# A change to a kernel

A Trainium2 kernel in Tile. Each change is traced through the code before it is run; then its result is given, and at the end why.

## The inputs

From the reference program:

~~~python
kernel_name = 'mk_adaln_ffn_d1_seqx_r4_4a0a41'
~~~

The reference program's inputs, by name, type and shape:

~~~text
x: float32 [2, 1024, 256]
cond_1024: float32 [2, 256]
L0_cond_Wx: float32 [256, 256]
L0_cond_Wh: float32 [256, 256]
L0_cond_b: float32 [256]
L0_ffn_gate_w: float32 [8, 256]
L0_ffn_wg: float32 [8, 1024, 256]
L0_ffn_wu: float32 [8, 1024, 256]
L0_ffn_wd: float32 [8, 256, 1024]
~~~

## The kernel

This version passes the check below. Parts that the changes do not touch are left out, as marked.

~~~python
from contextlib import ExitStack
import concourse.bass as bass
import concourse.tile as tile
from concourse import mybir
from concourse.bass import ds
from concourse._compat import with_exitstack
F32 = mybir.dt.float32
F32R = mybir.dt.float32r
F16 = mybir.dt.float16
I32 = mybir.dt.int32
U32 = mybir.dt.uint32
AF = mybir.ActivationFunctionType
ALU = mybir.AluOpType
AX = mybir.AxisListType
PSUM = bass.MemoryType.PSUM
DRAM = bass.MemoryType.DRAM
P = 128
D = 256
NT = 2048
L = 16
R = 16
E = 8
FF = 1024
NIC = FF // P
SPE = NT // P
MT = 4
CAPS = (640, 608, 544, 480, 480, 480)
FIRST = 2
TAIL = 2
ROW = D + E
S0 = 8
S16 = 28
GRP = 4
NA = 8
ET = 2
TOL = 2.0**-18
# ... lines 37 to 39 left out
    def __init__(self, tc, engine):
        self.tc, self.engine = tc, engine
    def __getattr__(self, name):
        f = getattr(self.engine, name)
        return lambda *a, **k: self.tc.keep_in_program_order(f(*a, **k))
@with_exitstack
def rnn_moe(ctx, tc, xT, xrows, h0T, Wx, Wh, b, gw, W, out):
    nc = tc.nc
    pe = tc.keep_in_program_order
    vec, act, pool = (InOrder(tc, e) for e in (nc.vector, nc.scalar, nc.gpsimd))
    cst = ctx.enter_context(tc.tile_pool(name="cst", bufs=1))
    dram = ctx.enter_context(tc.tile_pool(name="dram", bufs=1, space=DRAM))
    ov = ctx.enter_context(tc.tile_pool(name="ov", bufs=1))
    wctx = ctx.enter_context(ExitStack())
    rows_d = dram.tile([NT, ROW], F32, name="rows_d")
    rows_e = dram.tile([NA * P, ROW], F32, name="rows_e")
    ig = cst.tile([P, 2, P + E], F32, name="ig")
    ident = cst.tile([P, P], F32, name="ident")
    iota_i = cst.tile([P, P], I32, name="iota_i")
    iota_f = cst.tile([P, P], F32, name="iota_f")
    part_i = cst.tile([P, R], I32, name="part_i")
    tokp1 = cst.tile([P, R], F32, name="tokp1")
    tok16 = cst.tile([P, R, 2], F16, name="tok16")
    iota16 = cst.tile([P, P], F16, name="iota16")
    trash = cst.tile([P, E * SPE // MT, MT], F32, name="trash").rearrange("p a b -> p (a b)")
    trash_i = cst.tile([P, E * SPE // MT, MT], I32, name="trash_i")
    upper = cst.tile([P, P], F16, name="upper")
    ones16 = cst.tile([P, P], F16, name="ones16")
    base = cst.tile([P, E], F16, name="base")
    keyc = cst.tile([P, E], F32, name="keyc")
    most = cst.tile([P, E, SPE], F32, name="most")
# ... lines 71 to 91 left out
    def thresholds():
        pool.tensor_scalar(most, iota_f[:, 0:SPE].unsqueeze(1).to_broadcast([P, E, SPE]), float(P), None, ALU.mult)
        caps = CAPS + (MT * P,) * FIRST
        for cap in dict.fromkeys(caps):
            k, n, full = caps.index(cap), caps.count(cap), cap // P
            pool.memset(most[:, k : k + n, 0:full], 2.0**20)
            if cap % P:
                pool.memset(most[:, k : k + n, full : full + 1], float(cap))
    pl = Pools()
    def open_pools(c):
        pl.wpool = c.enter_context(tc.tile_pool(name="wpool", bufs=2))
        pl.rawp = c.enter_context(tc.tile_pool(name="rawp", bufs=3))
        pl.hidp = c.enter_context(tc.tile_pool(name="hidp", bufs=4))
        pl.gp = c.enter_context(tc.tile_pool(name="gp", bufs=13))
        pl.pgu = c.enter_context(tc.tile_pool(name="pgu", bufs=4, space=PSUM))
        pl.ptp = c.enter_context(tc.tile_pool(name="ptp", bufs=2, space=PSUM))
        pl.py = c.enter_context(tc.tile_pool(name="py", bufs=1, space=PSUM))
    def open_late_pools(c):
        pl.yp = c.enter_context(tc.tile_pool(name="yp", bufs=4))
        pl.exp_ = c.enter_context(tc.tile_pool(name="extra", bufs=2))
    open_pools(wctx)
    rt = wctx.enter_context(tc.tile_pool(name="rt", bufs=2))
    def pgu_tile():
        return pl.pgu.tile([P, 512], F32, name="pgu_t", tag="pgu")
    def ptr_tile():
        return pl.ptp.tile([P, 512], F32, name="ptr", tag="ptr")
    def y_tile(i):
        return pl.py.tile([P, 512], F32, name=f"yb{i}")
    def raw_tile():
        return pl.rawp.tile([P, 2048], F32, name="raw", tag="raw")
    def split_tiles():
        t = {}
        for nm in ("gu_g", "gu_u"):
            t[nm] = [pl.wpool.tile([P, 2, FF], F32R, name=f"{nm}{i}", tag=f"{nm}{i}") for i in range(2)]
        t["d"] = [pl.wpool.tile([P, NIC, D], F32R, name=f"wd{i}", tag=f"wd{i}") for i in range(2)]
        return t
    def flat(t):
        return t.rearrange("p a c -> p (a c)")
    NAMES = ("gu_g", "gu_u", "d")
    def split_piece(t, raws, n):
        c, o = n // 2, n % 2 * 1024
        hi, lo = (flat(v)[:, o : o + 1024] for v in t[NAMES[c]])
        raw = raws[c][:, o : o + 1024]
        act.copy(hi, raw)
        return lambda: vec.tensor_tensor(lo, raw, hi.bitcast(F32), ALU.subtract)
    inv = cst.tile([P, P], F32, name="inv")
    gidx = cst.tile([P, P], I32, name="gidx")
    sidx = cst.tile([P, P], I32, name="sidx")
    flags = cst.tile([P, 3], F32, name="flags")
    flags_i = cst.tile([P, 3], I32, name="flags_i")
    inv_e = cst.tile([P, ET], F32, name="inv_e")
    def gather_index(gi, v):
        vec.tensor_scalar(gi, v, -1.0, 0.0, ALU.add, ALU.max)
    def scatter_index(si, v, e_):
        vec.scalar_tensor_tensor(e_, v, 0.0, trash[:, 0 : v.shape[1]], ALU.is_equal, ALU.mult)
        vec.scalar_tensor_tensor(si, v, -1.0, e_, ALU.add, ALU.add)
# ... lines 148 to 152 left out
    pl.xp = wctx.enter_context(tc.tile_pool(name="xp", bufs=2))
    def token_parts(pool, n):
        return [pool.tile([P, 2, n * P], F32R, name=f"{nm}{n}") for nm in ("xhi", "xlo")]
    def transpose_tokens(x, tiles, which, ks, pt=None):
        n = len(ks) * len(which) * P
        pt = ptr_tile()[:, 0:n] if pt is None else pt[:, 0:n]
        pt = pt.rearrange("p (k i c) -> p k i c", k=len(ks), i=len(which))
        for m, k in enumerate(ks):
            for j, i in enumerate(which):
                pe(nc.tensor.transpose(pt[:, m, j, :], tiles[i][:, k * (P + E) : k * (P + E) + P], ident))
        c = slice(which[0] * P, (which[-1] + 1) * P)
        kk = slice(ks[0], ks[-1] + 1)
        pf = pt.rearrange("p k i c -> p k (i c)")
        hi, lo = (t[:, kk, c] for t in x)
        act.copy(hi, pf)
        vec.tensor_tensor(lo, pf, hi.bitcast(F32), ALU.subtract)
    c1 = wctx.enter_context(ExitStack())
    rp = c1.enter_context(tc.tile_pool(name="rp", bufs=1))
    hp = c1.enter_context(tc.tile_pool(name="hp", bufs=3))
    rows2 = ov.tile([P, GRP * ROW], F32, name="rows2")
    wx = rp.tile([P, 2, D], F32, name="wx")
    wh = rp.tile([P, 2, D], F32, name="wh")
    bs = rp.tile([P, 2], F32, name="bs")
    h0 = rp.tile([P, 2, 2], F32, name="h0")
    zl = cst.tile([P, P], F32, name="zl")
    warm = rt.tile([P, 1], F32, name="warm")
    vec.memset(zl, 0.0)
    def load_x(eng, a, c):
        for k in range(2):
            eng.dma_start(xs[k][:, a:c], xT[k * P : (k + 1) * P, a:c])
# ... lines 183 to 196 left out
    def start_output():
        nc.sync.dma_start(out[0:NT, :], xrows)
        nc.sync.dma_start(out[NT : NT + MT * P, :], xrows[0 : MT * P, :])
    wh16 = rp.tile([P, 2, D], F16, name="wh16")
    wxs = [rp.tile([P, 2, D], F32R, name=f"wx{i}") for i in range(2)]
# ... lines 202 to 205 left out
    xw = [
        pl.hidp.tile([P, 512], F32R, name=nm, tag=nm).bitcast(F32).rearrange("p (j i t) -> p j i t", j=2, i=2)
        for nm in ("hh", "hl")
        for _ in range(4)
    ]
    acc = [[pgu_tile()[:, 0:P] for j in range(2)] for a in range(2)]
    pos_ps = y_tile(0)[:, 0 : (GRP + 1) * E].rearrange("p (i e) -> p i e", e=E)
    inv_ps = y_tile(1)[:, 0:P]
    def fl(t):
        return t.rearrange("p b q -> p (b q)")
    def bq(t):
        return t.rearrange("p (b q) -> p b q", b=2)
    for _ in range(2):
# ... lines 219 to 222 left out
    def x_first(i):
        r = S0 + i
        pt = ptr_tile()[:, 0 : 2 * P].rearrange("p (j t) -> p j t", j=2)
        for j in range(2):
            for k in range(2):
                pe(nc.tensor.matmul(pt[:, j, :], lhsT=wx[:, k, j * P : (j + 1) * P], rhs=xs[k][:, r * P : (r + 1) * P], start=(k == 0), stop=(k == 1)))
        vec.tensor_tensor(xw[r // 2][:, :, i, :], pt, bs.unsqueeze(2).to_broadcast([P, 2, P]), ALU.add)
    def x_split(n, k, eng, low=pool):
        m = order[n]
        hi, lo = (t[:, k, :] for t in xparts[n % 2])
        x = xs[k][:, m * 2 * P : (m + 1) * 2 * P]
        (act.copy if eng is act else eng.tensor_copy)(hi, x)
        low.tensor_tensor(lo, x, hi.bitcast(F32), ALU.subtract)
    def x_product(n, j):
        m = order[n]
        pt = ptr_tile()[:, 0 : 2 * P]
        ops = [(wxs[a][:, k, j * P : (j + 1) * P], xparts[n % 2][c][:, k, :]) for k in range(2) for a, c in ((0, 0), (1, 0), (0, 1))]
        for i, (l, r) in enumerate(ops):
            pe(nc.tensor.matmul(pt, lhsT=l, rhs=r, start=(i == 0), stop=(i == len(ops) - 1)))
        return pt
    def x_store(n, j, pt):
        vec.tensor_scalar(xw[order[n]][:, j].rearrange("p i t -> p (i t)"), pt, bs[:, j : j + 1], None, ALU.add)
    def seed(s, fresh=None):
        sh = 3 - s // L
        r = s % L
        for j in range(2):
            to = bq(acc[s % 2][j])[:, :, sh:64]
            if j == 1 and fresh is not None:
                vec.tensor_scalar(to, bq(fresh[:, r % 2 * P : (r % 2 + 1) * P])[:, :, 0 : 64 - sh], bs[:, j : j + 1], None, ALU.add)
            else:
                copy = act.copy if j == 1 and s >= 50 else vec.tensor_copy
                copy(to, bq(xw[r // 2][:, j, r % 2, :])[:, :, 0 : 64 - sh])
    early_tiles, late_tiles = [], []
    NO = len(CAPS)
    NS = -(-max(CAPS) // P)
    valid = ov.tile([P, E, SPE], F32, name="valid")
    key = ov.tile([P, E], F32, name="key")
    cnt = ov.tile([P, E], F32, name="cnt")
    ohk = ov.tile([P, E, E], F32, name="ohk")
    place = ov.tile([P, E, E], F32, name="place")
    rk = ov.tile([P, E], F32, name="rk")
    eid = ov.tile([P, E], F32, name="eid")
    eid_i = ov.tile([P, E], I32, name="eid_i")
    slot5 = ov.tile([P, NO, NS, E], F32, name="slot5")
    slots = ov.tile([P, NO * NS], F32, name="slots")
    gi5 = ov.tile([P, NO * NS], I32, name="gi5")
    si5 = ov.tile([P, NO * NS], I32, name="si5")
    gap = ov.tile([P, 1], F32, name="gap")
    eq = ov.tile([P, NO * NS], F32, name="eq")
    sel = ov.tile([P, R, E], F16, name="sel")
    hot_space = spare[1].bitcast(F16)
    groups = []
    for g in range(R // GRP):
        o = (g % 2) * 4 * GRP * P
        gr = {"r0": g * GRP, "n": GRP}
# ... lines 278 to 281 left out
    def route_tile(gr, r):
        i = r - gr["r0"]
        if i == 0:
            gr["mx"] = rt.tile([P, gr["n"], 8], F32, name="mx")
            gr["mi"] = rt.tile([P, gr["n"], 8], U32, name="mi")
        pt = ptr_tile()[:, 0:ROW]
        for k in range(2):
            pe(nc.tensor.matmul(pt[:, k * P : (k + 1) * P + E], lhsT=hall[k][:, r, :], rhs=ig[:, k, :], start=(k == 0), stop=(k == 1), skip_group_check=True))
        act.copy(gr["rows"][:, i, :], pt)
    def route_max(gr, r):
        i = r - gr["r0"]
        lg = gr["rows"][:, i, P : P + E]
        vec.max(gr["mx"][:, i, :], lg)
        vec.max_index(gr["mi"][:, i, :], gr["mx"][:, i, :], lg)
    def route_choice(gr):
        n = gr["n"]
        gr["oh"] = oh = rt.tile([P, n, 2, E], F32, name="oh")
        vec.tensor_tensor(
            oh,
            iota_f[:, 0:E].unsqueeze(1).unsqueeze(1).to_broadcast([P, n, 2, E]),
            gr["mi"][:, :, 0:2].unsqueeze(3).to_broadcast([P, n, 2, E]),
            ALU.is_equal,
        )
        vec.tensor_tensor(sel[:, gr["r0"] : gr["r0"] + n, :], oh[:, :, 0, :], oh[:, :, 1, :], ALU.add)
        gr["dl"] = dl = rt.tile([P, n], F32, name="dl")
        vec.tensor_tensor(dl, gr["mx"][:, :, 1], gr["mx"][:, :, 0], ALU.subtract)
    def rows_out(gr, cs):
        a, b = gr["r0"] * P, (gr["r0"] + gr["n"]) * P
        to = rows_e if b <= NA * P else rows_d
        for o, e in cs:
            nc.sync.dma_start(to[a:b, o:e].rearrange("(i p) c -> p i c", p=P), gr["rows"][:, :, o:e])
    def early_rows(g, eng):
        a, b = g * GRP * P, (g + 1) * GRP * P
        eng.dma_start(rows_d[a:b, :], rows_e[a:b, :])
    def route_exp(gr):
        gr["ex"] = rt.tile([P, gr["n"]], F32, name="ex")
        act.activation(gr["ex"], gr["dl"], AF.Exp)
    def route_position(gr):
        n, r0 = gr["n"], gr["r0"]
        w = n + 1
        ops = [(ones16, base.unsqueeze(1).to_broadcast([P, w, E]), pos_ps), (upper, sel[:, r0 : r0 + n, :], pos_ps[:, 0:n, :])]
        for r in range(r0 + n):
            m = max(0, r - r0 + 1)
            ops.append((ones16, sel[:, r : r + 1, :].to_broadcast([P, w - m, E]), pos_ps[:, m:w, :]))
        for m, (l, x, o) in enumerate(ops):
            pe(nc.tensor.matmul(
                o.rearrange("p i e -> p (i e)"), lhsT=l, rhs=x,
                start=(m == 0), stop=(m == len(ops) - 1), skip_group_check=True))
    def route_code(gr, between=iter(())):
        n = gr["n"]
        rows = route_rows(gr, between)
        tmp = rt.tile([P, n, 2, E], F32, name="tmp")
        next(rows)
        vec.tensor_tensor(tmp, gr["oh"], pos_ps[:, 0:n, :].unsqueeze(2).to_broadcast([P, n, 2, E]), ALU.mult)
        code = rt.tile([P, n, 2], F32, name="code")
        next(rows)
        vec.tensor_reduce(code, tmp, AX.X, ALU.add)
        next(rows)
        big = 1.5 * 2.0**23 * P
        vv = rt.tile([P, n, 2], F32, name="vv")
        vec.tensor_scalar(vv, code, 0.5 - P / 2, big, ALU.add, ALU.add)
        next(rows, None)
        gr["v"] = v = rt.tile([P, 2 * n, 2], F16, name="v")
        twice = lambda t: t.rearrange("p i c -> p (i c)").unsqueeze(2).to_broadcast([P, 2 * n, 2])
        vec.tensor_scalar(v, twice(vv), -big, 1.0 / P, ALU.add, ALU.mult)
        gr["m"] = m = rt.tile([P, 2 * n, 2], F16, name="m")
        next(rows, None)
        vec.scalar_tensor_tensor(m, v, -float(P), twice(code), ALU.mult, ALU.add)
        if gr["r0"] + n == NA:
            vec.tensor_scalar(gap, pos_ps[:, n, 0:1], -1.0 / P, float(ET), ALU.mult, ALU.add)
            vec.tensor_scalar(base[:, 0:1], gap, 0.0, None, ALU.max)
    def route_onehot(gr, part):
        n = gr["n"]
        sh = [P, 2 * n, P // 2, 2]
        pairs = lambda t: t.rearrange("p i (m t) -> p i m t", t=2)
        if part == 1:
            bv = gr["bv"].rearrange("p (i c) (m t) -> p i (c m) t", c=2, t=2)
            tok = tok16[:, gr["r0"] : gr["r0"] + n, :].unsqueeze(2).to_broadcast([P, n, P, 2])
            vec.tensor_tensor(bv, bv, tok, ALU.mult)
            return
        hot, x = ((gr["bv"], gr["v"]), None, (gr["am"], gr["m"]))[part]
        count = iota16.rearrange("p (m t) -> p m t", t=2).unsqueeze(1).to_broadcast(sh)
        vec.tensor_tensor(pairs(hot), count, x.unsqueeze(2).to_broadcast(sh), ALU.is_equal)
    def route_slots(gr, i):
        for c in range(2):
            first = gr["r0"] + i == 0 and c == 0
            last = gr["r0"] + i == R - 1 and c == 1
            pe(nc.tensor.matmul(inv_ps, lhsT=gr["am"][:, 2 * i + c, :], rhs=gr["bv"][:, 2 * i + c, :], start=first, stop=last, skip_group_check=True))
    def route_rows(gr, between):
        n, ex = gr["n"], gr["ex"]
        sm = rt.tile([P, n], F32, name="sm")
        vec.tensor_scalar(sm, ex, 1.0, None, ALU.add)
        yield
        pr = rt.tile([P, n, 2], F32, name="pr")
        vec.reciprocal(pr[:, :, 0], sm)
        yield
        vec.tensor_tensor(pr[:, :, 1], ex, pr[:, :, 0], ALU.mult)
        ohp = rt.tile([P, n, 2, E], F32, name="ohp")
        pool.tensor_tensor(ohp, gr["oh"], pr.unsqueeze(3).to_broadcast([P, n, 2, E]), ALU.mult)
        pool.tensor_tensor(gr["rows"][:, :, P : P + E], ohp[:, :, 0, :], ohp[:, :, 1, :], ALU.add)
        yield
        for f in between:
            f()
            yield
    def gather(idx, rows=rows_d):
        xg = pl.gp.tile([P, ROW], F32, name="xg")
        nc.gpsimd.indirect_dma_start(
            out=xg, out_offset=None, in_=rows[:, :],
            in_offset=bass.IndirectOffsetOnAxis(ap=idx, axis=0),
        )
        return xg
    def scatter(idx, y):
        return nc.gpsimd.indirect_dma_start(
            out=out[:, :], out_offset=bass.IndirectOffsetOnAxis(ap=idx, axis=0),
            in_=y, in_offset=None, compute_op=ALU.add,
        )
    def early_slots():
        gather_index(gidx[:, 0:ET], inv_ps[:, 0:ET])
        vec.tensor_copy(inv_e, inv_ps[:, 0:ET])
        eq_e = rt.tile([P, ET], F32, name="eq_e")
        scatter_index(sidx[:, 0:ET], inv_e, eq_e)
        early_tiles.extend(gather(gidx[:, i : i + 1], rows_e) for i in range(ET))
    x4 = token_parts(pl.xp, MT)
    def early_turn(i):
        transpose_tokens(x4, early_tiles, [i], [0, 1], pgu_tile())
    def all_slots():
        n = SPE * (FIRST - 1) + MT
        gather_index(gidx[:, ET:n], inv_ps[:, ET:n])
        vec.tensor_copy(inv, inv_ps)
        late_tiles.extend(gather(gidx[:, i : i + 1]) for i in range(ET, MT))
        vec.scalar_tensor_tensor(key, pos_ps[:, GRP, :], 8.0, keyc, ALU.mult, ALU.subtract)
        vec.scalar_tensor_tensor(cnt, iota_f[:, 0:E], -float(P * SPE), pos_ps[:, GRP, :], ALU.mult, ALU.add)
        scatter_index(sidx[:, ET:n], inv[:, ET:n], eq[:, 0 : n - ET])
    def expert_order():
        row = lambda t: t.unsqueeze(1).to_broadcast([P, E, E])
        col = lambda t: t.unsqueeze(2).to_broadcast([P, E, E])
        vec.tensor_tensor(place, row(key), col(key), ALU.is_gt)
        vec.tensor_reduce(rk, place, AX.X, ALU.add)
        vec.tensor_tensor(ohk, row(rk), col(iota_f[:, 0:E]), ALU.is_equal)
        yield
        vec.tensor_tensor(place, ohk, row(iota_f[:, 0:E]), ALU.mult)
        vec.tensor_reduce(eid, place, AX.X, ALU.add)
        vec.tensor_copy(eid_i, eid)
        yield
        vec.tensor_tensor(place, ohk, row(cnt), ALU.mult)
        vec.tensor_reduce(cnt, place, AX.X, ALU.add)
        vec.tensor_tensor(valid, cnt.unsqueeze(2).to_broadcast([P, E, SPE]), most, ALU.is_gt)
        yield
        sh = [P, NO, NS, E]
        of = inv.rearrange("p (e j) -> p j e", e=E)[:, 0:NS, :]
        vec.tensor_tensor(slot5, of.unsqueeze(1).to_broadcast(sh), ohk[:, 0:NO, :].unsqueeze(2).to_broadcast(sh), ALU.mult)
        vec.tensor_reduce(slots.rearrange("p (k j) -> p k j", k=NO), slot5, AX.X, ALU.add)
        yield
        sv = slots.rearrange("p (k j) -> p k j", k=NO)
        vec.scalar_tensor_tensor(sv, valid[:, 0:NO, 0:NS], 0.0, sv, ALU.is_equal, ALU.mult)
        gather_index(gi5, slots)
        scatter_index(si5, slots, eq)
        yield
        vec.tensor_reduce(flags[:, 1:2], valid, AX.XY, ALU.add)
    first_raws = [{}, {}]
    def first_load(e, c):
        first_raws[e][c] = raw_tile()
        nc.sync.dma_start(first_raws[e][c], W[e][:, c * 2048 : (c + 1) * 2048])
    def first_weights(c, o):
        hi, lo = (flat(v) for v in w_first[NAMES[c]])
        raw = first_raws[0][c]
        cc = slice(o, o + 512)
        if c == 0:
            pool.tensor_copy(hi[:, cc], raw[:, cc])
        else:
            act.copy(hi[:, cc], raw[:, cc])
        (pool if c == 0 else vec).tensor_tensor(lo[:, cc], raw[:, cc], hi[:, cc].bitcast(F32), ALU.subtract)
    df = ov.tile([P, 2, 2, 63], F32, name="df")
    def chunk_starts():
        for k in range(2):
            vec.tensor_tensor(df[:, k], inj[47][0][:, k, :, 1:64], bq(hall[k][:, L - 1, :])[:, :, 0:63], ALU.subtract)
    todo = {}
    def at(step, f, *args):
        todo.setdefault(step, []).append(lambda: f(*args))
    def run(step):
        for t in sorted(t for t in todo if t <= step):
            for f in todo.pop(t):
                f()
    for c in range(3):
        at(16 + c, first_load, 0, c)
        at(36 + 4 * c, first_load, 1, c)
        for o in range(4):
            at((22, 29, 37)[c] + 2 * o, first_weights, c, 512 * o)
    at(28, start_output)
    at(40, thresholds)
    for g, gr in enumerate(groups):
        for r in range(gr["r0"], gr["r0"] + gr["n"]):
            at(r + 49, route_tile, gr, r)
            at(max(61.1, r + 50) if g == 2 else min(r + 50, 64), route_max, gr, r)
    def group(g, choice, exp, position, rows, hot, slots):
        gr = groups[g]
        at(choice, route_choice, gr)
        at(exp, route_exp, gr)
        at(choice + 0.1, rows_out, gr, ((0, P), (P + E, ROW)))
        at(position, route_position, gr)
        at(position, route_code, gr, *rows)
        at(position, rows_out, gr, ((P, P + E),))
        for part, t in enumerate(hot):
            at(t, route_onehot, gr, part)
        for i in range(gr["n"]):
            at(slots, route_slots, gr, i)
    group(0, 53, 53.5, 54, (), (55, 55, 56), 57.5)
    group(1, 57, 57.5, 58, (), (59, 59, 59), 61)
    at(61, early_slots)
    group(2, 62, 62.5, 63, (), (), 66.6)
    at(64.12, route_onehot, groups[2], 0)
    group(3, 64, 64.1, 64.12, (iter([lambda p=p: route_onehot(groups[2], p) for p in (1, 2)]),), (65.3, 65.3, 65.3), 67.15)
    at(64.1, act.activation, warm, zl[:, 0:1], AF.Silu)
    at(64, early_turn, 0)
    at(64, early_turn, 1)
    at(56, early_rows, 0, nc.sync)
    at(64.9, early_rows, 1, act)
    at(67.15, all_slots)
    at(66.6, chunk_starts)
    inj = {}
    for s, q in ((15, 2), (31, 1), (47, 0)):
        t = (rp if q else ov).tile([P, 2, 2, 64], F16 if s + 1 < S16 else F32, name=f"inj{s}")
# ... lines 504 to 518 left out
    for s in range(S0, 64):
# ... lines 520 to 526 left out
        n, late = (s - S0 + 3) // 2, None
# ... lines 528 to 544 left out
        else:
            half = s + 1 < S16
            t = hp.tile([P, 2, 2, 64], F16 if half else F32, name="h16" if half else "h32")
# ... lines 548 to 567 left out
    okm = ov.tile([P, 1], F32, name="okm")
    okh = ov.tile([P, 1], F16, name="okh")
    def starts_flag(ps):
        pe(nc.tensor.matmul(ps, lhsT=ones16, rhs=okh, start=True, stop=True))
        vec.tensor_scalar(flags[:, 0:1], ps, P - 0.5, None, ALU.is_lt)
        vec.tensor_tensor(flags[:, 2:3], flags[:, 0:1], flags[:, 1:2], ALU.add)
        vec.tensor_copy(flags_i, flags)
    def starts_check():
        vec.tensor_tensor(df, df, df, ALU.mult)
        vec.tensor_scalar(df, df, TOL * TOL, None, ALU.is_le)
        vec.tensor_reduce(okm, df, AX.XYZ, ALU.min)
        vec.tensor_copy(okh, okm)
    def loop_tile(pool, rank, kth):
        hit = pool.tile([P, E, SPE], F32, name="hit")
        ht = pool.tile([P, SPE], F32, name="ht")
        hk = pool.tile([P, E], F32, name="hk")
        he = pool.tile([P, E, E], F32, name="he")
        oh = pool.tile([P, E], F32, name="ooh")
        oe = pool.tile([P, 1], F32, name="oe")
        oe_i = pool.tile([P, 1], I32, name="oe_i")
        oinv = pool.tile([P, 1], F32, name="oinv")
        oeq = pool.tile([P, 1], F32, name="oeq")
        gi = pool.tile([P, 1], I32, name="ogidx")
        si = pool.tile([P, 1], I32, name="osidx")
# ... lines 592 to 603 left out
        scatter_index(si, oinv, oeq)
        return gi, si, oe_i, oh
    with ExitStack() as c2:
        open_late_pools(c2)
        def products(lhs_rhs, pt=None, terms=((0, 0), (1, 0), (0, 1)), first=True):
            if pt is None:
                pt = pgu_tile()
            for i, j in terms:
                for n, (a, b) in enumerate(lhs_rhs):
                    pe(nc.tensor.matmul(
                        pt, lhsT=a[i], rhs=b[j],
                        start=(first and i + j + n == 0), stop=(j == 1 and n == len(lhs_rhs) - 1), skip_group_check=True))
            return pt
        def gated(pg, pu, between=lambda: None):
            g = pl.hidp.tile([P, 512], F32, name="g", bufs=2)[:, 0 : pg.shape[1]]
            act.activation(g, pg, AF.Silu)
            vec.tensor_tensor(g, g, pu, ALU.mult)
            between()
            return g
        def halves(src, space=None):
            n = src.shape[1]
            if space is None:
                hh = pl.hidp.tile([P, 512], F32R, name="hh")
                hl = pl.hidp.tile([P, 512], F32R, name="hl")[:, 0:n] if 2 * n > 512 else hh[:, n : 2 * n]
            else:
                hh, hl = space[:, 0:512], space[:, 512 : 512 + n]
            hh = hh[:, 0:n]
            act.copy(hh, src)
            vec.tensor_tensor(hl, src, hh.bitcast(F32), ALU.subtract)
            return hh, hl
        def pick(ts, k, c):
            return [t[:, k, c] for t in ts]
        class Job:
            def __init__(j, e=None, k=None, ids=None):
                j.e, j.k, j.ids = e, k, ids
                j.w, j.raws = None, {}
            def load(j, c):
                if c == 0:
                    if j.e is not None:
                        j.src = W[j.e]
                    else:
                        e = nc.values_load(j.ids, engines=[mybir.EngineType.SP], min_val=0, max_val=E - 1)
                        j.src = W[ds(e, 1)].rearrange("a p c -> p (a c)")
                j.raws[c] = raw_tile()
                nc.sync.dma_start(j.raws[c], j.src[:, c * 2048 : (c + 1) * 2048])
            def piece(j, n, after=None):
                if n == 0:
                    j.w = split_tiles()
                low = split_piece(j.w, j.raws, n)
                def rest():
                    low()
                    if after is not None and n % 2 == 1:
                        after.load(n // 2)
                return rest
        class Unit:
            def __init__(u, job, t0=0, cols=0, tiles=None, tab=None):
                u.job, u.tab, u.main = job, tab, cols > 0
                u.tiles = [] if tiles is None else tiles
                u.t0, u.cols, u.nt = t0, cols or P, max(1, -(-cols // P))
                u.width = [min(P, u.cols - i * P) for i in range(u.nt)]
                u.steps = NIC if u.main else 2
                u.hid, u.x, u.added = {}, None, []
                u.banks = lambda: [y_tile(i) for i in range(1 if u.nt <= 2 else 2)]
            def gather(u):
                if u.main:
                    e, k = u.job.e, u.job.k
                    o, gi, si = (e * SPE, gidx, sidx) if k is None else (k * NS, gi5, si5)
                    sl = [slice(o + i, o + i + 1) for i in range(u.t0, u.t0 + u.nt)]
                    u.idx = [si[:, c] for c in sl]
                    if not u.tiles:
                        u.tiles.extend(gather(gi[:, c]) for c in sl)
                    if k is None:
                        u.comb = [t[:, P + e : P + e + 1] for t in u.tiles]
                    return
                gi, si = u.tab[:2]
                u.idx = [si]
                u.tiles = [gather(gi)]
            def weigh(u, oh):
                t = pl.exp_.tile([P, MT, E], F32, name="cmt")
                for i, x in enumerate(u.tiles):
                    pe(nc.vector.tensor_tensor(t[:, i, :], x[:, P : P + E], oh, ALU.mult))
                cm = pl.exp_.tile([P, MT], F32, name="cm")
                pe(nc.vector.tensor_reduce(cm[:, 0 : u.nt], t[:, 0 : u.nt, :], AX.X, ALU.add))
                u.comb = [cm[:, i : i + 1] for i in range(u.nt)]
            def turn(u):
                if u.x is None:
                    u.x = token_parts(pl.xp, MT) if u.main else token_parts(pl.exp_, 1)
                if u.nt == 2:
                    transpose_tokens(u.x, u.tiles, range(2), [0, 1])
                elif u.nt == 1:
                    transpose_tokens(u.x, u.tiles, [0], [0, 1])
                else:
                    for k in range(2):
                        transpose_tokens(u.x, u.tiles, range(u.nt), [k])
                if not u.main:
                    u.weigh(u.tab[3])
                elif u.job.k is not None:
                    u.weigh(ohk[:, u.job.k, :])
            def front(u, s, between=None):
                w, x = u.job.w, u.x
                if u.main:
                    c = slice(s * P, (s + 1) * P)
                    n = u.cols
                    if 2 * n <= 512:
                        t = pgu_tile()
                        pt = [t[:, 0:n], t[:, n : 2 * n]]
                    else:
                        pt = [pgu_tile()[:, 0:n] for _ in range(2)]
                    pairs = [[(pick(w[nm], k, c), pick(x, k, slice(0, n))) for k in range(2)] for nm in NAMES[:2]]
                    if between is None:
                        pg, pu = (products(ab, p) for ab, p in zip(pairs, pt))
                    else:
                        pg, pu = (products(ab, p, ((0, 0), (1, 0)), ab is pairs[0]) for ab, p in zip(pairs, pt))
                        between()
                        for ab, p in zip(pairs, (pg, pu)):
                            products(ab, p, ((0, 1),))
                else:
                    c = slice(s * 512, (s + 1) * 512)
                    a = slice(0, P)
                    pg, pu = (products([(pick(x, k, a), pick(w[nm], k, c)) for k in range(2)]) for nm in NAMES[:2])
                u.hid[s] = pg, pu
            def gate(u, s, between=lambda: None):
                u.hid[s] = gated(*u.hid[s], between)
                if u.main:
                    space = None
                    if u is units[-1] and s >= TAIL + 2:
                        if s % 2 == 0:
                            u.space = pl.rawp.tile([P, 2048], F32R, name="hid", tag="raw")
                        space = u.space[:, s % 2 * 1024 : (s % 2 + 1) * 1024]
                    u.hid[s] = halves(u.hid[s], space)
            def middle(u, s):
                if not u.main:
                    pt = ptr_tile()
                    for i in range(4):
                        c = slice(i * P, (i + 1) * P)
                        pe(nc.tensor.transpose(pt[:, c], u.hid[s][:, c], ident))
                    u.hid[s] = halves(pt)
            def back(u, s, which=range(4), before_rows=lambda: None):
                if s == 0:
                    ys = [t.rearrange("p (m d) -> p m d", d=D) for t in u.banks()]
                    per = -(-u.nt // len(ys))
                    u.y = [(ys[i // per][:, i % per, :], i % per == 0) for i in range(u.nt)]
                h = u.hid[s]
                wd = u.job.w["d"]
                for i in range(u.nt if u.main else 4):
                    if i not in which:
                        continue
                    ic, m = (s, i) if u.main else (4 * s + i, 0)
                    yt, first = u.y[m]
                    w = u.width[m]
                    for n, (a, b) in enumerate(((0, 0), (0, 1), (1, 0))):
                        pe(nc.tensor.matmul(
                            yt[0:w, :], lhsT=h[a][:, i * P : i * P + w], rhs=wd[b][:, ic, :],
                            start=(ic == 0 and first and n == 0), stop=(ic == NIC - 1 and n == 2), skip_group_check=True))
                if s == u.steps - 1:
                    before_rows()
                    for i in range(u.nt):
                        if i not in which:
                            continue
                        w = u.width[i]
                        y = pl.yp.tile([P, D], F32, name="y")[0:w, :]
                        act.activation(y, u.y[i][0][0:w, :], AF.Copy, scale=u.comb[i][0:w, :])
                        ins = scatter(u.idx[i][0:w, :], y).ins
                        for o in u.added:
                            tc.declare_no_dep(ins, o, reason="a unit's tiles add to different rows")
                        u.added.append(ins)
        jobs = [Job(e=e) for e in range(FIRST)] + [Job(k=k, ids=eid_i[0:1, k : k + 1]) for k in range(NO)]
        units = [Unit(jobs[0], cols=ET * P, tiles=early_tiles), Unit(jobs[0], t0=ET, cols=(MT - ET) * P, tiles=late_tiles)]
        units[0].gather()
        units[0].banks = lambda: [pgu_tile()]
        jobs[0].w = w_first
        jobs[1].raws = first_raws[1]
        for i in range(2):
            units[i].x = [t[:, :, i * ET * P : (i + 1) * ET * P] for t in x4]
        units.append(Unit(jobs[1], cols=MT * P))
        for k, cap in enumerate(CAPS):
            cut = 2 * P if cap > MT * P else 0
            if cut:
                units.append(Unit(jobs[FIRST + k], cols=cut))
            units.append(Unit(jobs[FIRST + k], t0=cut // P, cols=cap - cut))
        units[-1].banks = lambda: [y_tile(0), ptr_tile(), y_tile(1), ptr_tile()]
        steps = [(i, s) for i, u in enumerate(units) for s in range(u.steps)]
        done = []
        split_at = {}
        for j in range(len(jobs) - 1):
            two = sum(u.job is jobs[j] for u in units) > 1
            for n, m in enumerate((2, 3, 4, 6, 7) if not two else (5, 7, 10, 11, 12, 15) if j == 0 else (3, 4, 7, 10, 12, 15)):
                split_at[j, m] = j + 1, n
            if not two:
                split_at[j + 1, 0] = j + 1, 5
        order_ops = expert_order()
        run(64)
        for n in range(len(steps)):
            i, s = steps[n]
            u = units[i]
            j = jobs.index(u.job)
            m = s + (NIC if i and units[i - 1].job is u.job else 0)
            if n == 0:
                run(64.1)
            u.front(s, (lambda: run(64.12)) if n == 0 else None)
            run(64 + n + 0.15)
            low = []
            if (j, m) in split_at:
                to, p = split_at.pop((j, m))
                u.gate(s, lambda: low.append(jobs[to].piece(p, jobs[to + 1] if to + 1 < len(jobs) else None)))
            else:
                u.gate(s)
            for f in low:
                f()
            done.append((u, s))
            run(64 + n + 0.3)
            if n in (4, 5, 6, 8, 10):
                next(order_ops)
            elif n == 16:
                starts_check()
            elif n == 20:
                next(order_ops, None)
                starts_flag(ptr_tile()[:, 0:1])
            if i == 0 and s == 6:
                units[1].gather()
                units[2].gather()
            elif i > 0 and s == 2 and i + 2 < len(units):
                units[i + 2].gather()
            if s == (6 if i == 0 else 5) and i + 1 < len(units):
                units[i + 1].turn()
            if 2 <= n < len(steps) - NIC + TAIL + 2:
                v, t = done[n - 2]
                v.back(t)
            run(64 + n + 0.6)
        assert not split_at
        for t, some in ((0, range(TAIL, NIC - 1)), (1, range(TAIL, NIC - 3)), (0, (NIC - 1,)), (1, range(NIC - 3, NIC))):
            for i in some:
                u.back(i, (t,))
# ... lines 837 to 842 left out
    with tc.If(special[0] > 0):
        more = nc.values_load(flags_i[0:1, 1:2], min_val=0, max_val=E * SPE)
        with tc.If(more > 0), ExitStack() as c3:
            open_pools(c3)
            open_late_pools(c3)
            kc = pl.exp_.tile([P, 1], F32, name="kc", bufs=1)
            rank = pl.exp_.tile([P, E, SPE], F32, name="rank", bufs=1)
# ... lines 850 to 873 left out
def stepwise(ctx, tc, xT, xrows, h0T, Wx, Wh, b, W, out, ig, iota_f):
    nc = tc.nc
    fp = ctx.enter_context(tc.tile_pool(name="fp", bufs=1))
    fw = ctx.enter_context(tc.tile_pool(name="fw", bufs=2))
    pa = ctx.enter_context(tc.tile_pool(name="pa", bufs=2, space=PSUM))
    xs = fp.tile([P, 2, NT], F32, name="fxs")
    wx = fp.tile([P, 2, D], F32, name="fwx")
    wh = fp.tile([P, 2, D], F32, name="fwh")
    bs = fp.tile([P, 2], F32, name="fbs")
    xw = fp.tile([P, 2, R, 2, 64], F32, name="fxw")
    hall = fp.tile([P, 2, R, 2, 64], F32, name="fhall")
    hs = fp.tile([P, 2, R, 2], F32, name="fhs")
    yacc = fp.tile([P, R, D], F32, name="fyacc")
# ... lines 887 to 892 left out
    for j in range(2):
        for g in range(4):
            pt = pa.tile([P, 512], F32, name="fpt")
# ... lines 896 to 898 left out
    with tc.For_i(0, 64, 1) as q:
        xq = fw.tile([P, 2, R, 2], F32, name="fxq")
        nc.vector.tensor_copy(xq, xw[:, :, :, :, ds(q, 1)].rearrange("p j r b o -> p j r (b o)"))
        for r in range(R):
            pt = pa.tile([P, 2, 2], F32, name="fph")
# ... lines 904 to 906 left out
            pre = fw.tile([P, 2, 2], F32, name="fpre")
# ... lines 908 to 911 left out
    comb = fp.tile([P, R, E], F32, name="fcomb")
    for r in range(R):
        lg = fw.tile([P, E], F32, name="flg")
        pt = pa.tile([P, E], F32, name="fpl")
# ... lines 916 to 918 left out
        mx = fw.tile([P, 8], F32, name="fmx")
        mi = fw.tile([P, 8], U32, name="fmi")
        mif = fw.tile([P, 2], F32, name="fmif")
# ... lines 922 to 924 left out
        pr = fw.tile([P, 4], F32, name="fpr")
# ... lines 926 to 930 left out
        oh = fw.tile([P, 2, E], F32, name="foh")
# ... lines 932 to 934 left out
    ec = fp.tile([P, 1], F32, name="fec")
    nc.vector.memset(ec, -1.0)
    with tc.For_i(0, E, 1) as e:
        w = fp.tile([P, 3 * NT], F32, name="fw_e")
        nc.sync.dma_start(w, W[ds(e, 1)].rearrange("a p c -> p (a c)"))
        nc.vector.tensor_scalar(ec, ec, 1.0, None, ALU.add)
        ohe = fw.tile([P, E], F32, name="fohe")
        nc.vector.tensor_scalar(ohe, iota_f[:, 0:E], ec, None, ALU.is_equal)
        cw = fw.tile([P, R, E], F32, name="fcw")
        nc.vector.tensor_tensor(cw, comb, ohe.unsqueeze(1).to_broadcast([P, R, E]), ALU.mult)
        ce = fw.tile([P, R], F32, name="fce")
        nc.vector.tensor_reduce(ce, cw, AX.X, ALU.add)
        for g in range(4):
            hid = fw.tile([P, NIC, 512], F32, name="fhid")
            for ic in range(NIC):
                gu = []
                for m in range(2):
                    pt = pa.tile([P, 512], F32, name="fpt")
# ... lines 953 to 958 left out
            for i in range(4):
                r = 4 * g + i
                pt = pa.tile([P, D], F32, name="fpy")
# ... lines 962 to 966 left out
_INS = ["xT", "xrows", "h0T", "Wx", "Wh", "b", "gw", "W"]
def kernel(x, cond_1024, L0_cond_Wx, L0_cond_Wh, L0_cond_b, L0_ffn_gate_w, L0_ffn_wg, L0_ffn_wu, L0_ffn_wd):
# ... lines 969 to 989 left out
    for name in _INS:
        a = _np.ascontiguousarray(ins[name])
        arrays[f"in_{name}_dram"] = a
        args.append(nc.dram_tensor(f"in_{name}_dram", a.shape, _mybir.dt.from_np(a.dtype), kind="ExternalInput").ap())
    out = nc.dram_tensor("out_0_dram", (NT + MT * P, D), _mybir.dt.float32, kind="ExternalOutput").ap()
# ... lines 995 to 1000 left out
~~~

## The check

Each version is built for the chip and then run in the instruction-level simulator with its race detector on. The run must end, and the outputs must be finite and agree with the reference within bounds. A version can fail by a data race, a semaphore race, a deadlock, NaN or inf, wrong values, a read of memory that it has not written, or a refusal by the build. The simulator fills memory that was never written with NaN and refuses most reads of bytes that still belong to an earlier tile. Tile gives a tile its slot at its first write; tiles of one tag take their slots in the order in which the code first writes them, while other ready work may be reordered; a deadlock over slots is found when the kernel is built. The race detector takes semaphore waits and drains, with what follows from them, as order. Queue order serves between TensorE's matmuls and transposes, except in the row-tile case below; on another engine it does not order a compute instruction's write after an earlier compute instruction's read, whatever the distance. It also counts as data races, when nothing orders them, two engines on one PSUM bank and 32-partition quadrant, reads included; two matmuls from different row tiles of one tiling mode into one bank and quadrant; and two Pool instructions in which different Q7 cores both read or both write the same 16 partitions, the cores being counted from each operand's start partition. A wait on an engine's compute instruction covers its earlier compute instructions. Most reads of SBUF or PSUM bytes last written under another tensor's name are refused, padding included.

## Change 1, to the kernel above

~~~diff
--- before.py
+++ after.py
@@ -52,7 +52,6 @@
     ov = ctx.enter_context(tc.tile_pool(name="ov", bufs=1))
     wctx = ctx.enter_context(ExitStack())
     rows_d = dram.tile([NT, ROW], F32, name="rows_d")
-    rows_e = dram.tile([NA * P, ROW], F32, name="rows_e")
     ig = cst.tile([P, 2, P + E], F32, name="ig")
     ident = cst.tile([P, P], F32, name="ident")
     iota_i = cst.tile([P, P], I32, name="iota_i")
@@ -307,12 +306,8 @@
         vec.tensor_tensor(dl, gr["mx"][:, :, 1], gr["mx"][:, :, 0], ALU.subtract)
     def rows_out(gr, cs):
         a, b = gr["r0"] * P, (gr["r0"] + gr["n"]) * P
-        to = rows_e if b <= NA * P else rows_d
         for o, e in cs:
-            nc.sync.dma_start(to[a:b, o:e].rearrange("(i p) c -> p i c", p=P), gr["rows"][:, :, o:e])
-    def early_rows(g, eng):
-        a, b = g * GRP * P, (g + 1) * GRP * P
-        eng.dma_start(rows_d[a:b, :], rows_e[a:b, :])
+            nc.sync.dma_start(rows_d[a:b, o:e].rearrange("(i p) c -> p i c", p=P), gr["rows"][:, :, o:e])
     def route_exp(gr):
         gr["ex"] = rt.tile([P, gr["n"]], F32, name="ex")
         act.activation(gr["ex"], gr["dl"], AF.Exp)
@@ -327,29 +322,27 @@
             pe(nc.tensor.matmul(
                 o.rearrange("p i e -> p (i e)"), lhsT=l, rhs=x,
                 start=(m == 0), stop=(m == len(ops) - 1), skip_group_check=True))
-    def route_code(gr, between=iter(())):
+    def route_code(gr):
         n = gr["n"]
-        rows = route_rows(gr, between)
+        rows = route_rows(gr)
         tmp = rt.tile([P, n, 2, E], F32, name="tmp")
         next(rows)
         vec.tensor_tensor(tmp, gr["oh"], pos_ps[:, 0:n, :].unsqueeze(2).to_broadcast([P, n, 2, E]), ALU.mult)
         code = rt.tile([P, n, 2], F32, name="code")
         next(rows)
         vec.tensor_reduce(code, tmp, AX.X, ALU.add)
-        next(rows)
+        next(rows, None)
         big = 1.5 * 2.0**23 * P
         vv = rt.tile([P, n, 2], F32, name="vv")
         vec.tensor_scalar(vv, code, 0.5 - P / 2, big, ALU.add, ALU.add)
-        next(rows, None)
         gr["v"] = v = rt.tile([P, 2 * n, 2], F16, name="v")
         twice = lambda t: t.rearrange("p i c -> p (i c)").unsqueeze(2).to_broadcast([P, 2 * n, 2])
         vec.tensor_scalar(v, twice(vv), -big, 1.0 / P, ALU.add, ALU.mult)
         gr["m"] = m = rt.tile([P, 2 * n, 2], F16, name="m")
-        next(rows, None)
         vec.scalar_tensor_tensor(m, v, -float(P), twice(code), ALU.mult, ALU.add)
-        if gr["r0"] + n == NA:
-            vec.tensor_scalar(gap, pos_ps[:, n, 0:1], -1.0 / P, float(ET), ALU.mult, ALU.add)
-            vec.tensor_scalar(base[:, 0:1], gap, 0.0, None, ALU.max)
+    def early_gap():
+        vec.tensor_scalar(gap, pos_ps[:, GRP, 0:1], -1.0 / P, float(ET), ALU.mult, ALU.add)
+        vec.tensor_scalar(base[:, 0:1], gap, 0.0, None, ALU.max)
     def route_onehot(gr, part):
         n = gr["n"]
         sh = [P, 2 * n, P // 2, 2]
@@ -367,7 +360,7 @@
             first = gr["r0"] + i == 0 and c == 0
             last = gr["r0"] + i == R - 1 and c == 1
             pe(nc.tensor.matmul(inv_ps, lhsT=gr["am"][:, 2 * i + c, :], rhs=gr["bv"][:, 2 * i + c, :], start=first, stop=last, skip_group_check=True))
-    def route_rows(gr, between):
+    def route_rows(gr):
         n, ex = gr["n"], gr["ex"]
         sm = rt.tile([P, n], F32, name="sm")
         vec.tensor_scalar(sm, ex, 1.0, None, ALU.add)
@@ -379,14 +372,10 @@
         ohp = rt.tile([P, n, 2, E], F32, name="ohp")
         pool.tensor_tensor(ohp, gr["oh"], pr.unsqueeze(3).to_broadcast([P, n, 2, E]), ALU.mult)
         pool.tensor_tensor(gr["rows"][:, :, P : P + E], ohp[:, :, 0, :], ohp[:, :, 1, :], ALU.add)
-        yield
-        for f in between:
-            f()
-            yield
-    def gather(idx, rows=rows_d):
+    def gather(idx):
         xg = pl.gp.tile([P, ROW], F32, name="xg")
         nc.gpsimd.indirect_dma_start(
-            out=xg, out_offset=None, in_=rows[:, :],
+            out=xg, out_offset=None, in_=rows_d[:, :],
             in_offset=bass.IndirectOffsetOnAxis(ap=idx, axis=0),
         )
         return xg
@@ -400,10 +389,10 @@
         vec.tensor_copy(inv_e, inv_ps[:, 0:ET])
         eq_e = rt.tile([P, ET], F32, name="eq_e")
         scatter_index(sidx[:, 0:ET], inv_e, eq_e)
-        early_tiles.extend(gather(gidx[:, i : i + 1], rows_e) for i in range(ET))
+        early_tiles.extend(gather(gidx[:, i : i + 1]) for i in range(ET))
     x4 = token_parts(pl.xp, MT)
-    def early_turn(i):
-        transpose_tokens(x4, early_tiles, [i], [0, 1], pgu_tile())
+    def early_turn():
+        transpose_tokens(x4, early_tiles, range(ET), [0, 1], pgu_tile())
     def all_slots():
         n = SPE * (FIRST - 1) + MT
         gather_index(gidx[:, ET:n], inv_ps[:, ET:n])
@@ -469,35 +458,34 @@
             at((22, 29, 37)[c] + 2 * o, first_weights, c, 512 * o)
     at(28, start_output)
     at(40, thresholds)
+    maxima = {r: r + 49.5 for r in range(R)}
+    maxima.update({9: 59.5, 10: 60.6, 11: 61, 12: 62.2, 13: 62.3, 14: 64.05, 15: 64.06})
     for g, gr in enumerate(groups):
         for r in range(gr["r0"], gr["r0"] + gr["n"]):
             at(r + 49, route_tile, gr, r)
-            at(max(61.1, r + 50) if g == 2 else min(r + 50, 64), route_max, gr, r)
-    def group(g, choice, exp, position, rows, hot, slots):
+            at(maxima[r], route_max, gr, r)
+    def group(g, choice, exp, position, code, hot, slots):
         gr = groups[g]
         at(choice, route_choice, gr)
         at(exp, route_exp, gr)
         at(choice + 0.1, rows_out, gr, ((0, P), (P + E, ROW)))
         at(position, route_position, gr)
-        at(position, route_code, gr, *rows)
-        at(position, rows_out, gr, ((P, P + E),))
+        at(code, route_code, gr)
+        at(code, rows_out, gr, ((P, P + E),))
         for part, t in enumerate(hot):
             at(t, route_onehot, gr, part)
         for i in range(gr["n"]):
             at(slots, route_slots, gr, i)
-    group(0, 53, 53.5, 54, (), (55, 55, 56), 57.5)
-    group(1, 57, 57.5, 58, (), (59, 59, 59), 61)
-    at(61, early_slots)
-    group(2, 62, 62.5, 63, (), (), 66.6)
-    at(64.12, route_onehot, groups[2], 0)
-    group(3, 64, 64.1, 64.12, (iter([lambda p=p: route_onehot(groups[2], p) for p in (1, 2)]),), (65.3, 65.3, 65.3), 67.15)
-    at(64.1, act.activation, warm, zl[:, 0:1], AF.Silu)
-    at(64, early_turn, 0)
-    at(64, early_turn, 1)
-    at(56, early_rows, 0, nc.sync)
-    at(64.9, early_rows, 1, act)
-    at(67.15, all_slots)
-    at(66.6, chunk_starts)
+    group(0, 52.5, 52.6, 53.5, 53.5, (54, 54, 55), 56.5)
+    group(1, 56.5, 56.6, 57.5, 57.5, (58, 58, 58), 59.9)
+    at(58.1, early_gap)
+    at(60, early_slots)
+    group(2, 61, 61.1, 62, 62, (62.4, 64.1, 64.1), 65.12)
+    at(63.5, early_turn)
+    group(3, 64.07, 64.08, 65.1, 65.13, (65.2, 65.3, 66.3), 67.65)
+    at(64.09, act.activation, warm, zl[:, 0:1], AF.Silu)
+    at(67.65, all_slots)
+    at(68.6, chunk_starts)
     inj = {}
     for s, q in ((15, 2), (31, 1), (47, 0)):
         t = (rp if q else ov).tile([P, 2, 2, 64], F16 if s + 1 < S16 else F32, name=f"inj{s}")
@@ -605,14 +593,14 @@
         return gi, si, oe_i, oh
     with ExitStack() as c2:
         open_late_pools(c2)
-        def products(lhs_rhs, pt=None, terms=((0, 0), (1, 0), (0, 1)), first=True):
+        def products(lhs_rhs, pt=None):
             if pt is None:
                 pt = pgu_tile()
-            for i, j in terms:
+            for i, j in ((0, 0), (1, 0), (0, 1)):
                 for n, (a, b) in enumerate(lhs_rhs):
                     pe(nc.tensor.matmul(
                         pt, lhsT=a[i], rhs=b[j],
-                        start=(first and i + j + n == 0), stop=(j == 1 and n == len(lhs_rhs) - 1), skip_group_check=True))
+                        start=(i + j + n == 0), stop=(j == 1 and n == len(lhs_rhs) - 1), skip_group_check=True))
             return pt
         def gated(pg, pu, between=lambda: None):
             g = pl.hidp.tile([P, 512], F32, name="g", bufs=2)[:, 0 : pg.shape[1]]
@@ -699,7 +687,7 @@
                     u.weigh(u.tab[3])
                 elif u.job.k is not None:
                     u.weigh(ohk[:, u.job.k, :])
-            def front(u, s, between=None):
+            def front(u, s):
                 w, x = u.job.w, u.x
                 if u.main:
                     c = slice(s * P, (s + 1) * P)
@@ -710,13 +698,7 @@
                     else:
                         pt = [pgu_tile()[:, 0:n] for _ in range(2)]
                     pairs = [[(pick(w[nm], k, c), pick(x, k, slice(0, n))) for k in range(2)] for nm in NAMES[:2]]
-                    if between is None:
-                        pg, pu = (products(ab, p) for ab, p in zip(pairs, pt))
-                    else:
-                        pg, pu = (products(ab, p, ((0, 0), (1, 0)), ab is pairs[0]) for ab, p in zip(pairs, pt))
-                        between()
-                        for ab, p in zip(pairs, (pg, pu)):
-                            products(ab, p, ((0, 1),))
+                    pg, pu = (products(ab, p) for ab, p in zip(pairs, pt))
                 else:
                     c = slice(s * 512, (s + 1) * 512)
                     a = slice(0, P)
@@ -783,7 +765,6 @@
             units.append(Unit(jobs[FIRST + k], t0=cut // P, cols=cap - cut))
         units[-1].banks = lambda: [y_tile(0), ptr_tile(), y_tile(1), ptr_tile()]
         steps = [(i, s) for i, u in enumerate(units) for s in range(u.steps)]
-        done = []
         split_at = {}
         for j in range(len(jobs) - 1):
             two = sum(u.job is jobs[j] for u in units) > 1
@@ -792,16 +773,8 @@
             if not two:
                 split_at[j + 1, 0] = j + 1, 5
         order_ops = expert_order()
-        run(64)
-        for n in range(len(steps)):
-            i, s = steps[n]
-            u = units[i]
-            j = jobs.index(u.job)
-            m = s + (NIC if i and units[i - 1].job is u.job else 0)
-            if n == 0:
-                run(64.1)
-            u.front(s, (lambda: run(64.12)) if n == 0 else None)
-            run(64 + n + 0.15)
+        def shut(n):
+            u, s, j, m = step_of(n)
             low = []
             if (j, m) in split_at:
                 to, p = split_at.pop((j, m))
@@ -810,25 +783,41 @@
                 u.gate(s)
             for f in low:
                 f()
-            done.append((u, s))
+        def step_of(n):
+            i, s = steps[n]
+            u = units[i]
+            return u, s, jobs.index(u.job), s + (NIC if i and units[i - 1].job is u.job else 0)
+        run(64)
+        run(64.1)
+        for n in range(len(steps)):
+            i, s = steps[n]
+            u = units[i]
+            u.front(s)
+            run(64 + n + 0.15)
+            if n == 1:
+                shut(0)
+            run(64 + n + 0.2)
+            if n > 0:
+                shut(n)
             run(64 + n + 0.3)
-            if n in (4, 5, 6, 8, 10):
-                next(order_ops)
-            elif n == 16:
+            if n == 16:
                 starts_check()
             elif n == 20:
                 next(order_ops, None)
                 starts_flag(ptr_tile()[:, 0:1])
-            if i == 0 and s == 6:
-                units[1].gather()
-                units[2].gather()
-            elif i > 0 and s == 2 and i + 2 < len(units):
+            if s == (6 if i == 0 else 5) and i + 1 < len(units):
+                if i == 0:
+                    units[1].gather()
+                    units[2].gather()
+                units[i + 1].turn()
+            for _ in range({6: 1, 8: 2, 9: 2}.get(n, 0)):
+                next(order_ops)
+            if i > 0 and s == 2 and i + 2 < len(units):
                 units[i + 2].gather()
-            if s == (6 if i == 0 else 5) and i + 1 < len(units):
-                units[i + 1].turn()
-            if 2 <= n < len(steps) - NIC + TAIL + 2:
-                v, t = done[n - 2]
-                v.back(t)
+            if n < len(steps) - NIC + TAIL + 2:
+                for late in {2: (), 3: (0,), 4: (1, 2)}.get(n, (n - 2,) if n > 4 else ()):
+                    v, t = steps[late]
+                    units[v].back(t)
             run(64 + n + 0.6)
         assert not split_at
         for t, some in ((0, range(TAIL, NIC - 1)), (1, range(TAIL, NIC - 3)), (0, (NIC - 1,)), (1, range(NIC - 3, NIC))):
~~~

### Trace

1. The diff, hunk by hunk.
 - `rows_e` is dropped. `rows_out` writes every group to `rows_d`; `early_rows` is gone; `gather` always reads `rows_d`.
 - `route_code` and `route_rows` lose `between` and one yield. The gap and base update becomes `early_gap`.
 - `early_turn` turns both early tiles into one `pgu` tile.
 - Schedule: a `maxima` table, new times for the groups, `early_gap` 58.1, `early_slots` 60, `early_turn` 63.5, `all_slots` 67.65, `chunk_starts` 68.6.
 - `products` and `front` lose their split form.
 - The step loop gets `shut` and `step_of`. The gate of step 0 comes after front 1, `order_ops` advances at n = 6, 8, 9 (1, 2, 2 times), unit 1 and 2 gathers move next to `turn`, and back 0 and 1 shift to n = 3 and 4.

2. Do gathers from `rows_d` read unwritten rows? At 60, groups 0 and 1 (rows 0 to 1023) have been sent out at 52.6, 53.5, 56.6 and 57.5. The indices are `max(inv - 1, 0)`. After two groups the first 256 slots of expert 0 hold tokens below 1024, or 0, which gives row 0. `early_gap` raises `base[:, 0:1]` so that later groups start at slot 256 or above. All rows actually fetched are written. The later `rows_out` of groups 2 and 3 are writes after a read of one DRAM tile, for which Tile emits the waits. The late gathers come at n = 4, after the group 3 writes (64.17 and 65.13).

3. `early_gap`: it reads `pos_ps[:, GRP, 0:1]`, last written by group 1's `route_position` at 57.5. The next writer is group 2 at 62. Group 1's own position product used `base` before 58.1, and group 2's comes after. Values equal those of the old placement.

4. Order within equal keys. For group 0, route_max of r=3 is at 52.5 and `route_choice` at 52.5; the maxima are appended first, in the loop above `group(...)`. Group 1: r=7 at 56.5, choice 56.5, same. Group 2: r=11 at 61, choice 61, same. Group 3: r=14 and 15 at 64.05 and 64.06, choice 64.07. Each `route_tile` (r+49) precedes its maximum: 63 before 64.05, 64 before 64.06.

5. Group 2: code 62, one-hot part 0 at 62.4, parts 1 and 2 at 64.1, slots 65.12. Group 3: position 65.1, code 65.13, parts 65.2, 65.3, 66.3, slots 67.65, then `all_slots` appended to the same key. `run(65.15)` at n=1 takes 65.1, 65.12, 65.13 in sorted order. 67.65 exceeds `run(67.6)`, so it runs at n=4 in `run(68.15)`. The `start` of `inv_ps` is still only r=0, c=0, and the first matmul issued there.

6. `rt` tags with two buffers: group 2's `oh` at 61 follows group 0's last use at 53.5; group 3's `v` at 65.13 follows group 1's at 58. The one-hot halves, g%2, are reused at 62.4 after slots at 56.5, and at 65.2 after 59.9. No tile waits on a later accessor. Lines 278 to 281, which place the rows, are left out.

7. Is there a slot cycle in `pgu` (four slots)? `acc` holds four until the recurrence ends. `early_turn` takes one whose `acc` readers are finished or already issued (exact lines 548 to 567 left out, but 63.5 runs by `run(64)` at the latest). Then front 0 and front 1 are live together, one tile each as 2*256 = 512, both closed at n=1. At n=3 the output bank is one tile more, held to the last back of unit 0 at n=9, beside at most one front tile at a time. Four suffice.

8. Backs: n=3 does 0, n=4 does 1 and 2, n=5 does 3, n=6 does 4. Each gate precedes its back. Unit 1's back 0 is at n=10 and takes `yb0`, whose last `pos_ps` read is in `all_slots` at n=4. `hh` and `hl` have four buffers: at n=4 the steps 1 to 4 are live at most, step 0 having been consumed at n=3. That fits exactly, and the write for step 4 waits only on back 0, which is earlier on PE.

9. Generator `expert_order`. Segment 1 writes `place`, `rk`, `ohk`. Segment 2 writes `eid`, then `vec.tensor_copy(eid_i, eid)`. Segment 3: `valid`. Segment 4: `slots`. Segment 5: `gi5`, `si5`. Old calls: n = 4, 5, 6, 8, 10, so `eid_i` was written at n=5. New calls: segment 1 at n=6, segments 2 and 3 at n=8, segments 4 and 5 at n=9. Inputs `key` and `cnt` exist from n=4.

10. Who reads these? `gi5` is first read by `units[3].gather()` at i=1, s=2, n=10: after n=9, so good. `ohk` is read by `weigh` later still.

11. Who reads `eid_i`? `Job(k=k, ids=eid_i[0:1, k : k + 1])`, in `load(0)`: `nc.values_load(j.ids, engines=[SP], ...)`. When is jobs[2].load(0) first issued? For j=0, two units share the job, so m runs over (5, 7, 10, 11, 12, 15) with pieces 0 to 5. Thus split_at[0, 5] = (1, 0) and split_at[0, 7] = (1, 1). At n=7, i=0, s=7: `step_of(7)` gives j=0, m=7. `shut(7)` pops (1, 1) and calls `jobs[1].piece(1, jobs[2])`. The returned `rest` runs `low()`, then, as `n % 2 == 1`, `after.load(1 // 2)`, that is jobs[2].load(0).

12. jobs[2] is `Job(k=0, ids=eid_i[0:1, 0:1])`, with `e` None, so the `values_load` branch is taken. In program order this load is at n=7, inside `shut(7)`. The only printed writer, segment 2, is traced at n=8. At n=7 just one `next` has been made (n=6), and it stopped at the yield after `ohk`.

13. Can anything order it right? Tile derives dependencies from the order of tracing: a read traced before the write gets no read-after-write edge, and the later write instead waits for the read. `eid_i` is a fresh tile in `ov`, bufs=1, used nowhere else in printed lines. No printed memset touches it. The SP register load therefore reads four bytes that were never written under that name. The old calls put `eid_i` at n=5, two steps ahead of n=7.

14. Remaining places: `chunk_starts` at 68.6 runs at n=4 or 5, before `starts_check` at n=16. `next(order_ops, None)` at n=20 still produces `flags[:, 1:2]`. The simplified `products` gives start on the first matmul of each of the two column ranges of one `pgu` bank, one complete group after the other, as other units already do; a cleared bit on the finished half harms nothing.

15. Weighing. The routing moves, the merged DRAM tensor and the PSUM slots all close. The expert index read at n=7 precedes its only writer at n=8 on every schedule, since the order is fixed by tracing. Forecast: a read of never-written memory in `eid_i`, met either when Tile resolves the unwritten tile or when the simulator runs the load; even with some value present, the wrong expert's weights would follow.

Verdict before the run: it reads memory that it has not written, or goes out of bounds (chance of passing: 4 in 100).

### Result

The version read memory that it had not written, or went out of bounds.

~~~text
RuntimeError: Attempt to read data for sbuf tensor eid_i_203 (id: 64) accessed memory that's uninitialized
~~~

## Trying a fix

Steps 11 to 13 found this fault: `eid_i_203` in the message is the tile `eid_i`, read at n=7 by `jobs[2].load(0)` and written only at n=8. The table `{6: 1, 8: 2, 9: 2}` sets it off; segment 2 must be traced by n=6.

~~~diff
--- before.py
+++ after.py
@@ -811,5 +811,5 @@
                     units[2].gather()
                 units[i + 1].turn()
-            for _ in range({6: 1, 8: 2, 9: 2}.get(n, 0)):
+            for _ in range({6: 2, 8: 1, 9: 2}.get(n, 0)):
                 next(order_ops)
             if i > 0 and s == 2 and i + 2 < len(units):
~~~

Segments 1 and 2 now both run at n=6, after `all_slots` at n=4 and before the load at n=7, so the load gets a true read-after-write wait. Segment 3 stays at n=8 and segments 4 and 5 at n=9; five calls remain, and `gi5` still precedes n=10. No slot or byte is added. What remains is a second fault of the large reschedule, hidden behind the stopped run; the steps on slots and routing make that unlikely. Chance of passing: 85 in 100.

The patched version passed the check.

The run confirms that `eid_i` is written before its load; the patched version was not run on a chip. The patch cures the fault with one table line: tracing segment 2 at n=6 gives Tile the write to wait for. It gives up one part of the change, the place of that segment at n=8, and keeps the rest of the reschedule. No second fault appeared in the simulator.

## Why change 1 failed

The deciding rule is that in straight code Tile gives a read a read-after-write edge only from a write traced before it; it comes from Tile's taking dependencies in traced order, and the check refuses reads of unwritten memory. Before the change, the calls at n=4 and n=5 protected the load by tracing the write two steps ahead of it.

A chip would be harmed too (not run): the code has the load take leftover bytes as the expert number, so the wrong weights may be fetched or the index may be out of range.

The trace in hindsight. Steps 11 to 13 decided it, and they hold. Step 15 left open whether Tile or the simulator would object first; the message reports a read of uninitialised SBUF data. Steps 6 and 7 leaned on left-out lines (placement of the rows, the last readers of `acc`). The patched version keeps the routing times, the pool use and the early gathers from the whole of `rows_d`, so the doubts closed in steps 2 to 8 caused no failure in the simulator.

To carry over. When code that writes a tile is moved in the traced order, as here by moving the calls that advance a generator, list where each moved piece is traced, down to the order within one loop step, and compare it with the first reader of each tile that the piece writes, including loads hidden in callbacks such as `after.load`.
